# A change to a kernel

A Trainium2 kernel in Tile for eight cores. Each change is traced through the code before it is run; then its result is given, and at the end why.

## The inputs

From the reference program:

~~~python
kernel_name = 'mk_prb_d1_jaxref_r4_431418'
~~~

The reference program's inputs, by name, type and shape, before any split over the cores:

~~~text
L0_attn_hidden_states: bfloat16 [8, 512, 512]
L0_attn_w_q: bfloat16 [512, 512]
L0_attn_w_kv: bfloat16 [64, 512]
L0_attn_w_proj: bfloat16 [512, 512]
L0_attn_b_proj: bfloat16 [512]
L0_ffn_gate_w: bfloat16 [32, 512]
L0_ffn_gate_bias: bfloat16 [32]
L0_ffn_fc1_w: bfloat16 [256, 512]
L0_ffn_fc2_w: bfloat16 [512, 256]
L0_ffn_w1: bfloat16 [32, 256, 256]
L0_ffn_w2: bfloat16 [32, 256, 256]
L0_ffn_shared_up_w: bfloat16 [1024, 512]
L0_ffn_shared_down_w: bfloat16 [512, 1024]
~~~

## The kernel

This version passes the check below. Parts that the changes do not touch are left out, as marked.

~~~python
import numpy as np
import ml_dtypes
import concourse.tile as tile
import concourse.bass as bass
from concourse import mybir
from concourse.dve_ops import TENSOR_MUL_SAT, TENSOR_TENSOR_REDUCE_ADD_MIN
from concourse.libnrt import (PhysicalAddress, get_dma_mask_from_physical,
                              logical_to_physical_core_id)
F32 = mybir.dt.float32
BF = mybir.dt.bfloat16
FP16 = mybir.dt.float16
U16 = mybir.dt.uint16
U32 = mybir.dt.uint32
I32 = mybir.dt.int32
AF = mybir.ActivationFunctionType
ALU = mybir.AluOpType
AX = mybir.AxisListType
NBF = ml_dtypes.bfloat16
def input_shard_spec():
    return {"L0_attn_hidden_states": (("core_a", "core_b", "hbm"), None, None)}
def _tables():
    d = 32
# ... lines 23 to 33 left out
    tb = np.stack([cq, sq, ck, sk], 1)
    return np.ascontiguousarray(
        tb.reshape(4, 128, 4, 32).transpose(1, 0, 2, 3)).astype(np.float32)
def kernel(tc, ins, outs):
    nc = tc.nc
    x = ins["L0_attn_hidden_states"][0]
    W = {k[3:]: v for k, v in ins.items()}
    of = outs[0].rearrange("b s f -> (b s) f")
    E = mybir.EngineType
# ... lines 43 to 59 left out
    with tc.sbuf_pool(name="s", bufs=1) as sp, tc.psum_pool(name="pa", bufs=1) as pa:
        def T(shape, dt, name, bufs=1, tag=None):
            return sp.tile(shape, dt, name=name, bufs=bufs, tag=tag or name)
        def PS(name, shape=(128, 512), dt=F32, tag="mm", bufs=None, pool=pa):
            bufs = bufs or {"mm": 2}.get(tag, 1)
            return pool.tile(list(shape), dt, name=name, tag=tag, bufs=bufs)
        man = tc.manual_schedule(engines={E.PE, E.Activation, E.DVE, E.SP, E.Pool})
        man.__enter__()
        def tload(dst, src):
            return nc.sync.dma_start_transpose(out=dst, in_=src)
        def loadT(name, src, cols, **kw):
            t = T([128, cols // 128, src.shape[0]], BF, name, **kw)
            tload(t[:], src)
            return t
        xs = T([128, 4, 512], BF, "xs")
        for b in range(4):
            (nc.sync if b < 2 else nc.scalar).dma_start(out=xs[:, b, :], in_=x[b * 128:(b + 1) * 128, :])
        xT = loadT("xT", x, 512, tag="b4")
        gT = loadT("gT", W["ffn_gate_w"][:, :], 512)
# ... lines 79 to 82 left out
        cht = cct[:, 1280:1464].bitcast(FP16)
        idn, tri = cbt[:, 0:128], cbt[:, 128:256]
        gbias = T([128, 32], BF, "gbias")
        nc.scalar.dma_start(out=gbias[:],
# ... lines 87 to 123 left out
        def wnext(n):
            for _ in range(n):
                next(wl, None)
        wnext(3)
        gsc = T([128, 4, 8], F32, "gsc")
# ... lines 129 to 156 left out
        nc.vector.scalar_tensor_tensor(nb[:], mv[:, :, 0], -1.0, rs[:], op0=ALU.mult, op1=ALU.mult)
        pb1_cm = tc.psum_pool(name="pb1", bufs=1)
        pb1 = pb1_cm.__enter__()
        GA = lambda name, shape, dt=F32: PS(name, shape, dt, tag="ga", bufs=2, pool=pb1)
        pg = GA("pg", (128, 5, 32))
        for c in range(4):
            nc.tensor.matmul(pg[:, 4, :], lhsT=ones[:], rhs=gT[:, c, :], start=(c == 0), stop=False,
                             skip_group_check=True)
        for b in range(4):
            for c in range(4):
                nc.tensor.matmul(pg[:, b, :], lhsT=xT[:, c, b * 128:(b + 1) * 128], rhs=gT[:, c, :],
                                 start=False, stop=(b == 3 and c == 3), skip_group_check=True)
        bce = lambda ap: ap.unsqueeze(2).broadcast_to([128, 4, 32])
        lg = T([128, 4, 32], F32, "lg")
# ... lines 171 to 173 left out
        def normv(b):
            if b < 2:
                nc.scalar.activation(xn[:, b, :], xs[:, b, :], AF.Identity, bias=nb[:, b:b + 1], scale=rs[:, b:b + 1])
            else:
                nc.vector.tensor_scalar(xn[:, b, :], xs[:, b, :], mv[:, b, 0:1], rs[:, b:b + 1],
                                        op0=ALU.subtract, op1=ALU.mult)
        def norm(b):
            if b < 2:
                normv(b)
            pt = PS(f"xt{b}", (128, 4, 128), BF, tag="q", bufs=2, pool=pb1)
            for c in range(4):
                nc.tensor.transpose(pt[:, c, :], xn[:, b, c * 128:(c + 1) * 128], idn)
            return pt
        xt = {}
        for b in (2, 3):
# ... lines 189 to 196 left out
        for b in range(4):
            if b > 1:
                xt[b] = norm(b)
            nc.scalar.copy(xnT[:, :, b * 128:(b + 1) * 128], xt[b][:])
        nc.vector.tensor_scalar(sg[:], sg[:], 1.0, None, op0=ALU.add)
        nc.vector.reciprocal(sg[:], sg[:])
# ... lines 203 to 206 left out
        def up(i, tag, ev=True):
            p = upp[i] = PS(f"up{i}", tag=tag, pool=pa if tag != "pp" else psp)
            for c in range(4):
                nc.tensor.matmul(p[:], lhsT=upT[:, c, i * 128:(i + 1) * 128], rhs=xnT[:, c, :],
                                 start=(c == 0), stop=(c == 3))
            if ev:
                up_out(i)
        def up_out(i):
            p = upp[i]
            if i > 5:
                nc.vector.tensor_scalar(hs[:, i, :], p[:], 0.0, None, op0=ALU.max)
            else:
                nc.scalar.activation(hs[:, i, :], p[:], AF.Relu)
        def sq(i, dve):
            if dve:
                nc.vector.tensor_tensor(hs[:, i, :], hs[:, i, :], hs[:, i, :], ALU.mult)
            else:
                nc.scalar.activation(hs[:, i, :], hs[:, i, :], AF.Square)
        pk = PS("pk", (128, 4, 64), tag="mm")
        for b in range(4):
            for c in range(4):
                nc.tensor.matmul(pk[:, b, :], lhsT=xnT[:, c, b * 128:(b + 1) * 128], rhs=wkvT[:, c, :],
                                 start=(b == 0 and c == 0), stop=(b == 3 and c == 3), skip_group_check=True)
        kf = T([128, 4, 32], F32, "kf")
        nc.scalar.copy(kf[:], pk[:, :, 0:32])
        nc.scalar.copy(vaug[:, :, 0:32], pk[:, :, 32:64])
        pq, qf = {}, {}
        def qproj(b):
            pq[b] = PS(f"pq{b}", tag="q", pool=pb1, bufs=2)
            for c in range(4):
                nc.tensor.matmul(pq[b][:], lhsT=xnT[:, c, b * 128:(b + 1) * 128], rhs=wqT[:, c, :],
                                 start=(c == 0), stop=(c == 3))
            tag = "pb" if b in (0, 3) else "pT"
            qf[b] = T([128, 16, 32], BF if b < 3 else F32, f"qf{b}", 3, tag)
            nc.scalar.copy(qf[b][:].rearrange("p h d -> p (h d)"), pq[b][:])
        qproj(0)
        t8 = T([128, 16, 8], F32, "t8")
# ... lines 244 to 256 left out
        pr = GA("pr", (128, 5, 4))
        nc.tensor.matmul(pr[:, 0:4, :], lhsT=tri, rhs=sel[:], start=True, stop=False, skip_group_check=True)
        for b in range(3):
            nc.tensor.matmul(pr[:, b + 1:4, :], lhsT=ones[:],
                             rhs=sel[:, b:b + 1, :].broadcast_to([128, 3 - b, 4]),
                             start=False, stop=False, skip_group_check=True)
        for b in range(4):
            nc.tensor.matmul(pr[:, 4, :], lhsT=ones[:], rhs=sel[:, b, :], start=False, stop=(b == 3),
                             skip_group_check=True)
        qproj(3)
        xlp = T([128, 512, 2], BF, "xlp")
        def xlat(l):
            p = PS(f"xl{l}", tag=f"y{l}")
            for c in range(4):
                nc.tensor.matmul(p[:], lhsT=fc1T[:, c, l * 128:(l + 1) * 128], rhs=xnT[:, c, :],
                                 start=(c == 0), stop=(c == 3))
            nc.scalar.copy(xlp[:, :, l], p[:])
        xlat(0)
        qkT = T([128, 4, 5, 128], BF, "qkT")
# ... lines 276 to 281 left out
        for b in range(4):
            pl.tensor_tensor(qk[b][:, 512:640].rearrange("p (j d) -> p j d", j=4),
                             k1[:, 0, b:b + 1, :].broadcast_to([128, 4, 32]),
                             k1[:, 1, b:b + 1, :].broadcast_to([128, 4, 32]), ALU.add)
        def rotary_ops(b, eng):
            dt, tb = (BF, tabh) if b < 3 else (F32, tab)
            q1 = T([128, 16, 32], dt, f"q1{b}", 3, "t")
            q2 = T([128, 16, 32], dt, f"q2{b}", 3, "h")
            pv = qf[b]
            bc = lambda k, lo, hi: tb[:, b, k, lo:hi].unsqueeze(1).broadcast_to([128, 16, hi - lo])
            yield eng.tensor_tensor(q1[:], pv[:], bc(0, 0, 32), ALU.mult)
            yield eng.tensor_tensor(q2[:, :, 0:16], pv[:, :, 16:32], bc(1, 0, 16), ALU.mult)
            yield eng.tensor_tensor(q2[:, :, 16:32], pv[:, :, 0:16], bc(1, 16, 32), ALU.mult)
            yield eng.tensor_tensor(qk[b][:, 0:512].rearrange("p (h d) -> p h d", d=32), q1[:], q2[:], ALU.add)
        def rotary(b, eng):
            for _ in rotary_ops(b, eng):
                pass
        def flip(b):
            tload(qkT[:, b], qk[b][:])
        rotary(3, nc.gpsimd)
        regs, shp, py, hh = {}, {}, {}, {}
        def load_counts(*engines):
            for en in engines:
                _, regs[en] = nc.values_load_multi_w_load_instructions(
                    cnti[0:1, 0:4], engines=[en], min_val=1, max_val=512,
                    skip_runtime_bounds_check_because="counts of 512 tokens, at least 1")
        def shapes():
            for g in range(4):
                n_pe, n_act, n_dve = regs[E.PE][g], regs[E.Activation][g], regs[E.DVE][g]
                sp1, sp2 = nc.tensor.shape_register(2 * g), nc.tensor.shape_register(2 * g + 1)
                nc.tensor.move_shape([sp1, sp2], [[(1, n_pe)], [(2, n_pe)]])
                sa1, sa2, sa3 = (nc.scalar.shape_register(3 * g + i) for i in range(3))
                nc.scalar.move_shape([sa1, sa2, sa3], [[(1, n_act), (512, 2)], [(1, n_act)], [(2, n_act)]])
                sv = (nc.vector.shape_register(2 * g), nc.vector.shape_register(2 * g + 1))
                nc.vector.move_shape(list(sv), [[(1, n_dve)], [(2, n_dve)]])
                shp[g] = (sp1, sp2, sa1, sa2, sa3, sv)
# ... lines 318 to 327 left out
        a16 = T([128, 16, 16], FP16, "a16")
        a16r = T([128, 16, 8, 16], FP16, "a16r", 3, "pT")
        nc.vector.tensor_scalar(gneg[:], gm[:, :, 0:4], -2e30, -1e30, op0=ALU.not_equal, op1=ALU.mult)
        nc.vector.tensor_tensor(msb[:].rearrange("p b (g k) -> p b g k", g=4),
# ... lines 332 to 365 left out
        nc.vector.tensor_tensor(xpos[:].rearrange("p g b j -> p b g j"),
                                cht[:, 176:184].unsqueeze(1).unsqueeze(1).broadcast_to([128, 4, 4, 8]),
                                v[:].unsqueeze(3).broadcast_to([128, 4, 4, 8]), ALU.mult)
        pw = [PS(f"pw{l}", (128, 4, 128), BF, tag="mm") for l in range(2)]
        for l in range(2):
            for b in range(4):
                nc.tensor.transpose(pw[l][:, b, :], sw[:, l, b, :], idn)
            (nc.vector.tensor_copy, nc.scalar.copy)[l](swT[:, :, l], pw[l][:].rearrange("p b t -> p (b t)"))
        pi = GA("pi", (128, 128))
        for b in range(4):
            for g in range(4):
                nc.tensor.matmul(pi[:, g * 32:(g + 1) * 32],
                                 lhsT=a16r[:, b * 4 + g].rearrange("p a b -> p (a b)"),
                                 rhs=b16[:, b * 4 + g, :], start=(b == 0 and g == 0), stop=(b == 3 and g == 3),
                                 skip_group_check=True)
        qproj(1)
        qproj(2)
        r0 = rotary_ops(0, nc.vector)
        for g in range(4):
            nc.vector.tensor_copy(idw[32 * g:32 * g + 32, 0:32], pi[32 * g:32 * g + 32, g * 32:(g + 1) * 32])
        nc.vector.tensor_copy(idx[:, 0:128], pi[:])
        for _ in r0:
            pass
        flip(0)
        wnext(1)
        load_counts(E.PE, E.Activation)
        pc = GA("pc", (128, 128))
        nc.tensor.matmul(pc[:], lhsT=cht[:, 48:176], rhs=xpos[:].rearrange("p g b j -> p (g b j)"),
                         start=True, stop=True)
        up(0, "y0")
        up(1, "y1")
        nc.vector.tensor_scalar(cidx[:, :, 0:32], pc[:].rearrange("p (g c) -> p g c", g=4), 512.0, None, op0=ALU.add)
        rotary(1, nc.vector)
        flip(1)
        rotary(2, nc.vector)
        xg = T([128, 4, 516, 2], BF, "xg")
        swg = T([128, 516, 2], BF, "swg")
        nc.gpsimd.indirect_copy(out=swg[:].rearrange("p s l -> p (s l)").bitcast(F32),
                                data=swT[:].rearrange("p s l -> p (s l)").bitcast(F32),
                                idxs=idw[:, 0:33], i_know_this_is_slow=True)
        rw = [swg] + [T([128, 512, 2], BF, f"rw{a}") for a in range(1, 4)]
        for a in range(1, 4):
            nc.sync.dma_start(out=rw[a][0:128:32], in_=swg[a:128:32, 0:512, :])
        flip(2)
        flip(3)
        wnext(1)
        for g in range(4):
            nc.gpsimd.indirect_copy(out=xg[:, g].rearrange("p s l -> p (s l)").bitcast(F32),
                                    data=xlp[:].rearrange("p s l -> p (s l)").bitcast(F32),
                                    idxs=idx[:, g * 32:g * 32 + 33], i_know_this_is_slow=True)
        swb = []
        for g in range(4):
            for a in range(4):
                t = T([128, 512, 2], BF, f"swb{g}{a}", 6, "swb")
                nc.gpsimd.partition_broadcast(t[:].rearrange("p s l -> p (s l)"),
                                              rw[a][32 * g:32 * g + 1, 0:512, :].rearrange("p s l -> p (s l)"))
                swb.append(t)
        nc.gpsimd.tensor_tensor(warm[:], warm[:], warm[:], ALU.add)
        pb1_cm.__exit__(None, None, None)
        projT = T([128, 4, 512], BF, "projT", 1, "xnT")
        ps_cm = tc.psum_pool(name="pb2", bufs=1, reuse_waits="tile")
        psp = ps_cm.__enter__()
        on = T([128, 4, 512], BF, "on", 1, "xnon")
        oT = T([128, 4, 4, 128], BF, "oT", 1, "wqT")
        def scores(*units):
            jobs = []
            for m in units:
                B, j = bs[m // 4], m % 4
                nm = f"s{B.b}_{B.n}_{j}"
                B.ps[j] = PS(nm, tag="y1") if B.late and j == 0 else PS(nm, tag="s", bufs=3, pool=psp)
                jobs.append([(B, j, u) for u in range(B.U)])
            for i in range(4):
                for job in jobs:
                    for B, j, u in job[i:i + 1]:
                        nk = B.nk
                        nc.tensor.matmul(B.ps[j][:, u * nk:(u + 1) * nk],
                                         lhsT=qkT[32 * j:32 * j + 32, B.b, B.n * B.U + u, :],
                                         rhs=qkT[32 * j:32 * j + 32, 0:B.b + 1, 4, :], start=True, stop=True)
        class Batch:
            def __init__(self, b, n):
                self.b, self.n, self.nk = b, n, 128 * (b + 1)
                self.U = {0: 4, 1: 2, 2: 1, 3: 1}[b]
                self.late = b == 2 and n > 0
                self.ps, self.pbs, self.pTs = {}, {}, {}
            def softmax(self, j):
                U, nk = self.U, self.nk
                if self.late:
                    i = (self.n * 4 + j) % 4
                    pb = self.pbs[j] = T([128, 1, nk], BF, f"pb{self.b}{self.n}{j}", 1,
                                         ("w1T10", "w1T11", "w2T00", "w2T01")[i])
                else:
                    if j == 0:
                        self.pb = T([128, U, 4, nk], BF, f"pb{self.b}{self.n}", 3, "pb")
                    pb = self.pb[:, :, j, :]
                ms = []
                for u in range(U):
                    s1 = self.ps[j][:, u * nk:(u + 1) * nk]
                    nmx = T([128, 1], F32, f"nmx{self.b}{self.n}{u}{j}", 8, "nmx")
                    nc.vector.custom_op(TENSOR_TENSOR_REDUCE_ADD_MIN, out=s1, in0=s1,
                                        in1=cbt[:, 768 - nk:768], s0=3e38, s1=-1.0,
                                        accum_out=nmx[:])
                    ms.append((s1, nmx))
                    if u < U - 1:
                        yield
                for u, (s1, nmx) in enumerate(ms):
                    nc.scalar.activation(pb[:, u, :], s1, AF.Exp, bias=nmx[:], scale=-1.0)
            def flip_pe(self, j, eng):
                t = self.pTs[j] = T([128, 3, 128], BF, f"pT{self.b}{self.n}{j}", 1,
                                    ("w2T10", "w2T11", "w1T20", "w1T21", "w2T20", "w2T21", "w1T30", "w1T31")[
                                                 (self.n * 4 + j) % 8])
                p = PS(f"fl{self.b}{self.n}{j}", (128, 3, 128), BF, tag="mm")
                for kb in range(3):
                    nc.tensor.transpose(p[:, kb, :], self.pbs[j][:, 0, kb * 128:(kb + 1) * 128], idn)
                eng(t[:], p[:])
            def flip(self):
                b, n, U = self.b, self.n, self.U
                self.pT = T([128, U * 4, b + 1, 128], BF, f"pT{b}{n}", 3, "pT")
                nc.sync.dma_start_transpose(out=self.pT[:].rearrange("p h k q -> p (h k) q"),
                                            in_=self.pb[:].rearrange("p u j k -> p (u j k)"))
            def av(self, w=0, heads=None):
                b, n, U = self.b, self.n, self.U
                u0, u1 = 2 * w, min(2 * w + 2, U)
                nh = 4 * (u1 - u0)
                heads = range(nh) if heads is None else heads
                if heads[0] == 0:
                    self.po = PS(f"po{b}{n}{w}", (128, nh, 33), tag="pp", pool=psp)
                po = self.po
                for h in heads:
                    for kb in range(b + 1):
                        nc.tensor.matmul(po[:, h, :], lhsT=self.pTs[h][:, kb, :] if self.late
                                         else self.pT[:, u0 * 4 + h, kb, :], rhs=vaug[:, kb, :],
                                         start=(h == 0 and kb == 0), stop=(h == nh - 1 and kb == b),
                                         skip_group_check=True)
            def av_out(self, w=0):
                b, n, U, po = self.b, self.n, self.U, self.po
                u0, u1 = 2 * w, min(2 * w + 2, U)
                nh = 4 * (u1 - u0)
                rc = T([128, 8], F32, f"rc{b}{n}{w}", 2, "rc")
                nc.vector.reciprocal(rc[:, 0:nh], po[:, :, 32])
                h0 = (n * U + u0) * 4
                nc.vector.tensor_tensor(
                    on[:, b, h0 * 32:(h0 + nh) * 32].rearrange("p (h d) -> p h d", d=32), po[:, :, 0:32],
                    rc[:, 0:nh].unsqueeze(2).broadcast_to([128, nh, 32]), ALU.mult)
            def out_t(self, cs):
                b = self.b
                pt = self.pt = PS(f"ot{b}{self.n}", (128, 4, 128), BF, tag="pp", pool=psp)
                for c in cs:
                    nc.tensor.transpose(pt[:, c, :], on[:, b, c * 128:(c + 1) * 128], idn)
            def out_c(self, cs):
                nc.scalar.copy(oT[:, self.b, cs[0]:cs[-1] + 1], self.pt[:, cs[0]:cs[-1] + 1, :])
        def ffn1(x_):
            g, e = divmod(x_, 8)
            sp1, sp2, sa1, sa2, sa3, sv = shp[g]
            o = (e % 4) * 256
            t = T([128, 2, 512], BF, f"t{x_}", 3, "t")
            h = hh[x_] = T([128, 2, 512], BF, f"h{x_}", 3, "h")
            for i in range(2):
                if i:
                    yield
                p = PS(f"u{x_}{i}")
                for l in range(2):
                    nc.tensor.matmul(p[:].shape_from_register(sp1),
                                     lhsT=w1T[g][e // 4][:, l, o + i * 128:o + i * 128 + 128],
                                     rhs=xg[:, g, 0:512, l].shape_from_register(sp2),
                                     start=(l == 0), stop=(l == 1))
                nc.vector.custom_op(TENSOR_MUL_SAT, out=t[:, i, :].shape_from_register(sv[0]),
                                    in0=p[:].shape_from_register(sv[0]),
                                    in1=swb[4 * g + e // 2][:, 0:512, e % 2].shape_from_register(sv[1]),
                                    s0=3e38, s1=0.0)
            nc.scalar.activation(h[:].shape_from_register(sa1), t[:].shape_from_register(sa1), AF.Square)
        def ffn2(x_):
            g, e = divmod(x_, 8)
            sp1, sp2, sa1, sa2, sa3, sv = shp[g]
            o = (e % 4) * 256
            if e == 0:
                py[g] = [PS(f"py{g}{l}", tag=f"y{l}") for l in range(2)]
            for l in range(2):
                for i in range(2):
                    nc.tensor.matmul(py[g][l][:].shape_from_register(sp1),
                                     lhsT=w2T[g][e // 4][:, i, o + l * 128:o + l * 128 + 128],
                                     rhs=hh[x_][:, i, :].shape_from_register(sp1),
                                     start=(e == 0 and i == 0), stop=(e == 7 and i == 1))
        def yout(g):
            sp1, sp2, sa1, sa2, sa3, sv = shp[g]
            nc.scalar.activation(yg[g][:, 0:512, 0].shape_from_register(sa3),
                                 py[g][0][:].shape_from_register(sa2), AF.Copy)
            if g < 3:
                nc.scalar.activation(yg[g][:, 0:512, 1].shape_from_register(sa3),
                                     py[g][1][:].shape_from_register(sa2), AF.Copy)
            else:
                nc.vector.tensor_copy(yg[g][:, 0:512, 1].shape_from_register(sv[1]),
                                      py[g][1][:].shape_from_register(sv[0]))
        acc = [T([128, 2, 512], F32, f"acc{i}", 1, f"w1T0{i}") for i in range(2)]
        dn = {}
        def down(b, half):
            if half == 0:
                dn[b] = PS(f"dn{b}", tag="pp", pool=psp) if b != 2 else PS("out2", tag="y0")
            p = dn[b]
            for c in range(4 * half, 4 * half + 4):
                nc.tensor.matmul(p[:], lhsT=hs[:, c, b * 128:(b + 1) * 128], rhs=downT[:, c, :],
                                 start=(c == 0), stop=(c == 7 and b != 2))
        def down_out(b):
            nc.vector.tensor_tensor(acc[b // 2][:, b % 2, :], dn[b][:], xs[:, b, :], ALU.add)
        def bias(b):
            nc.gpsimd.tensor_tensor(acc[b // 2][:, b % 2, :], acc[b // 2][:, b % 2, :], bpr[:], ALU.add)
        yab = T([128, 2, 516, 2], BF, "yab", 1, "b4")
        ylT = T([128, 512, 2], BF, "ylT", 1, "xlp")
        def gather(g):
            nc.gpsimd.indirect_copy(out=yab[:, g % 2].rearrange("p s l -> p (s l)").bitcast(F32),
                                    data=yg[g][:].rearrange("p s l -> p (s l)").bitcast(F32),
                                    idxs=cidx[:, g, 0:33], i_know_this_is_slow=True)
        def join(g):
            a = yab[:, 0, 0:512, :] if g == 1 else ylT[:]
            (nc.vector if g > 1 else nc.gpsimd).tensor_tensor(ylT[:], a, yab[:, g % 2, 0:512, :], ALU.add)
        outp = {}
        def proj(b, cs=range(4), stop=False):
            if b not in outp:
                outp[b] = PS(f"out{b}", tag="y1" if b == 3 else "mm")
            for c in cs:
                nc.tensor.matmul(outp[b][:], lhsT=oT[:, b, c, :], rhs=projT[:, c, :], start=(c == 0 and b != 2),
                                 stop=stop)
        tok = T([128, 1], F32, "tok")
        gath = [nc.dram_tensor(f"gath{b}", [8, 128, 512], BF) for b in range(4)]
        order = (0, 1, 3, 2)
        def fc2(b, stop=True):
            for c in range(2):
                nc.tensor.matmul(outp[b][:], lhsT=ylT[:, b * 128:(b + 1) * 128, c], rhs=fc2T[:, c, :],
                                 start=False, stop=(stop and c == 1))
        def finish(b):
            nc.vector.tensor_tensor(xs[:, b, :], outp[b][:], xs[:, b, :] if b == 2 else acc[b // 2][:, b % 2, :],
                                    ALU.add)
            nc.sync.dma_start(out=of[b * 128:(b + 1) * 128, :], in_=xs[:, b, :])
        bs = [Batch(0, 0)] + [Batch(1, n) for n in range(2)] + [Batch(2, n) for n in range(4)] + \
             [Batch(3, n) for n in range(4)]
        ALL = (0, 1, 2, 3)
        def flip_late(m):
            bs[m // 4].flip_pe(m % 4, nc.vector.tensor_copy if m in (24, 26) else nc.scalar.copy)
        def step(m, k, mid=None):
            B, j = (-1, -1) if m is None else divmod(m, 4)
            sm = iter(()) if m is None else bs[B].softmax(j)
            f1 = iter(()) if k is None else ffn1(k)
            next(sm, None)
            if mid is not None:
                mid()
            next(f1, None)
            for _ in sm:
                pass
            for _ in f1:
                pass
            if j == 3 and not bs[B].late:
                bs[B].flip()
        scores(0, 1)
        up(2, "mm", False)
        step(0, None)
        up_out(2)
        up(3, "mm")
        up(4, "y0")
        scores(2, 3)
        step(1, None)
        load_counts(E.DVE)
        shapes()
        up(5, "y1")
        up(6, "pp", False)
        up(7, "y0", False)
        step(2, None)
        step(3, None)
        up_out(6)
        up_out(7)
        scores(28, 4)
        wnext(2)
        pe_, out_ = {}, {}
        for i, k in enumerate((14, 15, 19, 20, 23, 24)):
            pe_[k] = (lambda i=i: down((0, 1, 3)[i // 2], i % 2))
            if i % 2:
                out_[k + 1] = (lambda i=i: down_out((0, 1, 3)[i // 2]))
        def plan_av(k, B, w=0):
            pe_[k] = lambda: bs[B].av(w)
            out_[k + 1] = lambda: bs[B].av_out(w)
        plan_av(4, 0, 0)
        plan_av(6, 0, 1)
        pe_[8] = lambda: bs[0].out_t(ALL)
        out_[9] = lambda: bs[0].out_c(ALL)
        plan_av(10, 7)
        plan_av(17, 1)
        plan_av(21, 8)
        plan_av(26, 9)
        for k in range(32):
            c = k // 4
            m = (28 + 2 * c, 4 + c, 29 + 2 * c, None)[k % 4]
            early = k % 8 == 1 and k > 1
            if early:
                ffn2(k - 2)
                yout(k // 8 - 1)
            step(m, k, out_.get(k))
            if k == 0:
                scores(29)
            if m is None:
                if k < 31:
                    scores(30 + 2 * c, 5 + c, 31 + 2 * c)
                else:
                    scores(12, 13, 14)
                if k in (7, 11):
                    for i in range(k - 7, k - 3):
                        sq(i, i % 2 == 1)
            if k in pe_:
                pe_[k]()
            if k > 1 and not early:
                ffn2(k - 2)
            if k % 2 == 1:
                wnext(1)
            if k == 20:
                gather(0)
                gather(1)
                join(1)
                bias(0)
            if k == 28:
                gather(2)
                bias(1)
                bias(3)
        wnext(30)
        def out2():
            outp[2] = dn[2]
            nc.tensor.matmul(outp[2][:], lhsT=ones[0:1, :], rhs=bpr[0:1, :], start=False, stop=False)
            fc2(2, False)
        ffn2(30)
        step(12, None)
        step(13, None)
        join(2)
        ffn2(31)
        yout(3)
        gather(3)
        nc.gpsimd.memset(tok[:], 0.0)
        scores(15, 16)
        step(14, None)
        step(15, None)
        proj(0)
        scores(17, 18)
        bs[2].av()
        join(3)
        bs[2].av_out()
        fc2(0)
        bs[2].out_t(ALL)
        step(16, None)
        down(2, 0)
        step(17, None)
        bs[2].out_c(ALL)
        scores(19, 20)
        flip_late(16)
        step(18, None)
        finish(0)
        flip_late(17)
        bs[10].av()
        proj(1)
        step(19, None)
        bs[10].av_out()
        scores(21, 22)
        flip_late(18)
        bs[10].out_t(ALL)
        fc2(1)
        step(20, None)
        bs[10].out_c(ALL)
        finish(1)
        flip_late(19)
        bs[3].av()
        down(2, 1)
        step(21, None)
        bs[3].av_out()
        scores(23, 24)
        flip_late(20)
        bs[3].out_t((0,))
        step(22, None)
        bs[3].out_c((0,))
        flip_late(21)
        bs[4].av()
        out2()
        step(23, None)
        bs[4].av_out()
        scores(25, 26)
        flip_late(22)
        bs[4].out_t((1,))
        proj(2, (0,))
        step(24, None)
        bs[4].out_c((1,))
        flip_late(23)
        proj(2, (1,))
        step(25, None)
        scores(27)
        flip_late(24)
        bs[5].av()
        proj(3, (0, 1))
        step(26, None)
        bs[5].av_out()
        flip_late(25)
        bs[5].out_t((2,))
        proj(3, (2, 3))
        step(27, None)
        bs[5].out_c((2,))
        flip_late(26)
        bs[6].av(0, (0, 1, 2))
        proj(2, (2,))
        flip_late(27)
        fc2(3)
        bs[6].av(0, (3,))
        bs[6].av_out()
        finish(3)
        bs[6].out_t((3,))
        bs[6].out_c((3,))
        proj(2, (3,), True)
        finish(2)
        ps_cm.__exit__(None, None, None)
        man.__exit__(None, None, None)
        with tc.collective(replica_groups=[list(range(8))], shared_outs=[g[:] for g in gath] + [tok[:]], sems=4) as cc:
            for arm in tc.SwitchCoreId([mybir.EngineType.Pool], n=512):
                rank = arm.logical % 8
                root = logical_to_physical_core_id(arm.logical - rank, arm.node_id_4 & 1, trn_type="TRN2")
                if rank:
                    pad = PhysicalAddress.from_phys(root, node_id=arm.node_id_4)
                    mask = get_dma_mask_from_physical(arm.pa.phys, root)
                    for b in order:
                        cc.remote_dma(gath[b][rank], xs[:, b, :], remote_sem=cc.sems[b],
                                      pid=pad.pnc, routing_id=pad.rid, dma_engine_mask=mask)
                else:
                    tot = 0
                    cc.wait_entry_barrier(synchronizes=[g[:] for g in gath])
                    for r in range(1, 8):
                        ph = logical_to_physical_core_id(arm.logical + r, arm.node_id_4 & 1, trn_type="TRN2")
                        tot += bin(get_dma_mask_from_physical(ph, root)).count("1")
                    for b in order:
                        cc.wait_inc(cc.sems[b], tot, acquire=[gath[b][:]])
                        nc.gpsimd.dma_start(out=outs[0][1:8, b * 128:(b + 1) * 128, :], in_=gath[b][1:8])
~~~

## The check

Each version is built for the chip and then run in the instruction-level simulator with its race detector on. The run must end, and the outputs must be finite and agree with the reference within bounds. A version can fail by a data race, a semaphore race, a deadlock, NaN or inf, wrong values, a read of memory that it has not written, or a refusal by the build. The simulator fills memory that was never written with NaN and refuses most reads of bytes that still belong to an earlier tile. Tile gives a tile its slot at its first write; tiles of one tag take their slots in the order in which the code first writes them, while other ready work may be reordered; a deadlock over slots is found when the kernel is built.

## Change 1, to the kernel above

~~~diff
--- before.py
+++ after.py
@@ -427,12 +427,16 @@
         psp = ps_cm.__enter__()
         on = T([128, 4, 512], BF, "on", 1, "xnon")
         oT = T([128, 4, 4, 128], BF, "oT", 1, "wqT")
-        def scores(*units):
+        def bank(name, tag, shape=(128, 512), dt=F32):
+            if tag == "s":
+                return PS(name, shape, dt, "s", 3, psp)
+            return PS(name, shape, dt, tag, pool=psp if tag == "pp" else pa)
+        def scores(*units, tags=None):
             jobs = []
-            for m in units:
+            for i, m in enumerate(units):
                 B, j = bs[m // 4], m % 4
                 nm = f"s{B.b}_{B.n}_{j}"
-                B.ps[j] = PS(nm, tag="y1") if B.late and j == 0 else PS(nm, tag="s", bufs=3, pool=psp)
+                B.ps[j] = bank(nm, tags[i] if tags else "y1" if B.late and j == 0 else "s")
                 jobs.append([(B, j, u) for u in range(B.U)])
             for i in range(4):
                 for job in jobs:
@@ -441,22 +445,17 @@
                         nc.tensor.matmul(B.ps[j][:, u * nk:(u + 1) * nk],
                                          lhsT=qkT[32 * j:32 * j + 32, B.b, B.n * B.U + u, :],
                                          rhs=qkT[32 * j:32 * j + 32, 0:B.b + 1, 4, :], start=True, stop=True)
+        late = [0]
         class Batch:
             def __init__(self, b, n):
                 self.b, self.n, self.nk = b, n, 128 * (b + 1)
                 self.U = {0: 4, 1: 2, 2: 1, 3: 1}[b]
                 self.late = b == 2 and n > 0
-                self.ps, self.pbs, self.pTs = {}, {}, {}
+                self.ps, self.pbs, self.pTs, self.pfs = {}, {}, {}, {}
             def softmax(self, j):
-                U, nk = self.U, self.nk
-                if self.late:
-                    i = (self.n * 4 + j) % 4
-                    pb = self.pbs[j] = T([128, 1, nk], BF, f"pb{self.b}{self.n}{j}", 1,
-                                         ("w1T10", "w1T11", "w2T00", "w2T01")[i])
-                else:
-                    if j == 0:
-                        self.pb = T([128, U, 4, nk], BF, f"pb{self.b}{self.n}", 3, "pb")
-                    pb = self.pb[:, :, j, :]
+                U, nk, b2 = self.U, self.nk, self.b == 2
+                if not self.late and j == 0:
+                    self.pb = T([128, U, 4, nk], BF, f"pb{self.b}{self.n}", 3, "pb")
                 ms = []
                 for u in range(U):
                     s1 = self.ps[j][:, u * nk:(u + 1) * nk]
@@ -465,30 +464,37 @@
                                         in1=cbt[:, 768 - nk:768], s0=3e38, s1=-1.0,
                                         accum_out=nmx[:])
                     ms.append((s1, nmx))
-                    if u < U - 1:
+                    if u < U - 1 or b2:
                         yield
+                if self.late:
+                    pb = self.pbs[j] = T([128, 1, nk], BF, f"pb{self.b}{self.n}{j}", 1,
+                                         ("w1T10", "w1T11", "w2T00", "w2T01")[late[0] % 4])
+                    late[0] += 1
+                else:
+                    pb = self.pb[:, :, j, :]
                 for u, (s1, nmx) in enumerate(ms):
                     nc.scalar.activation(pb[:, u, :], s1, AF.Exp, bias=nmx[:], scale=-1.0)
-            def flip_pe(self, j, eng):
-                t = self.pTs[j] = T([128, 3, 128], BF, f"pT{self.b}{self.n}{j}", 1,
-                                    ("w2T10", "w2T11", "w1T20", "w1T21", "w2T20", "w2T21", "w1T30", "w1T31")[
-                                                 (self.n * 4 + j) % 8])
-                p = PS(f"fl{self.b}{self.n}{j}", (128, 3, 128), BF, tag="mm")
+            def flip_pe(self, j, tag):
+                p = self.pfs[j] = bank(f"fl{self.b}{self.n}{j}", tag, (128, 3, 128), BF)
                 for kb in range(3):
                     nc.tensor.transpose(p[:, kb, :], self.pbs[j][:, 0, kb * 128:(kb + 1) * 128], idn)
-                eng(t[:], p[:])
+            def flip_out(self, j, eng):
+                tag = ("w2T10", "w2T11", "w1T20", "w1T21", "w2T20", "w2T21", "w1T30", "w1T31", "w2T30", "w2T31",
+                       "t", "t")[self.n * 4 + j - 4]
+                t = self.pTs[j] = T([128, 3, 128], BF, f"pT{self.b}{self.n}{j}", 3 if tag == "t" else 1, tag)
+                eng(t[:], self.pfs[j][:])
             def flip(self):
                 b, n, U = self.b, self.n, self.U
                 self.pT = T([128, U * 4, b + 1, 128], BF, f"pT{b}{n}", 3, "pT")
                 nc.sync.dma_start_transpose(out=self.pT[:].rearrange("p h k q -> p (h k) q"),
                                             in_=self.pb[:].rearrange("p u j k -> p (u j k)"))
-            def av(self, w=0, heads=None):
+            def av(self, w=0, heads=None, tag="pp"):
                 b, n, U = self.b, self.n, self.U
                 u0, u1 = 2 * w, min(2 * w + 2, U)
                 nh = 4 * (u1 - u0)
                 heads = range(nh) if heads is None else heads
                 if heads[0] == 0:
-                    self.po = PS(f"po{b}{n}{w}", (128, nh, 33), tag="pp", pool=psp)
+                    self.po = bank(f"po{b}{n}{w}", tag, (128, nh, 33))
                 po = self.po
                 for h in heads:
                     for kb in range(b + 1):
@@ -506,9 +512,9 @@
                 nc.vector.tensor_tensor(
                     on[:, b, h0 * 32:(h0 + nh) * 32].rearrange("p (h d) -> p h d", d=32), po[:, :, 0:32],
                     rc[:, 0:nh].unsqueeze(2).broadcast_to([128, nh, 32]), ALU.mult)
-            def out_t(self, cs):
+            def out_t(self, cs, tag="pp"):
                 b = self.b
-                pt = self.pt = PS(f"ot{b}{self.n}", (128, 4, 128), BF, tag="pp", pool=psp)
+                pt = self.pt = bank(f"ot{b}{self.n}", tag, (128, 4, 128), BF)
                 for c in cs:
                     nc.tensor.transpose(pt[:, c, :], on[:, b, c * 128:(c + 1) * 128], idn)
             def out_c(self, cs):
@@ -557,11 +563,11 @@
                                       py[g][1][:].shape_from_register(sv[0]))
         acc = [T([128, 2, 512], F32, f"acc{i}", 1, f"w1T0{i}") for i in range(2)]
         dn = {}
-        def down(b, half):
-            if half == 0:
-                dn[b] = PS(f"dn{b}", tag="pp", pool=psp) if b != 2 else PS("out2", tag="y0")
-            p = dn[b]
-            for c in range(4 * half, 4 * half + 4):
+        def down(b, part, parts=2):
+            if part == 0:
+                dn[b] = bank(f"dn{b}", "pp" if b != 2 else "y0")
+            p, w = dn[b], 8 // parts
+            for c in range(w * part, w * part + w):
                 nc.tensor.matmul(p[:], lhsT=hs[:, c, b * 128:(b + 1) * 128], rhs=downT[:, c, :],
                                  start=(c == 0), stop=(c == 7 and b != 2))
         def down_out(b):
@@ -578,9 +584,9 @@
             a = yab[:, 0, 0:512, :] if g == 1 else ylT[:]
             (nc.vector if g > 1 else nc.gpsimd).tensor_tensor(ylT[:], a, yab[:, g % 2, 0:512, :], ALU.add)
         outp = {}
-        def proj(b, cs=range(4), stop=False):
+        def proj(b, cs=range(4), stop=False, tag="mm"):
             if b not in outp:
-                outp[b] = PS(f"out{b}", tag="y1" if b == 3 else "mm")
+                outp[b] = bank(f"out{b}", tag)
             for c in cs:
                 nc.tensor.matmul(outp[b][:], lhsT=oT[:, b, c, :], rhs=projT[:, c, :], start=(c == 0 and b != 2),
                                  stop=stop)
@@ -598,8 +604,16 @@
         bs = [Batch(0, 0)] + [Batch(1, n) for n in range(2)] + [Batch(2, n) for n in range(4)] + \
              [Batch(3, n) for n in range(4)]
         ALL = (0, 1, 2, 3)
-        def flip_late(m):
-            bs[m // 4].flip_pe(m % 4, nc.vector.tensor_copy if m in (24, 26) else nc.scalar.copy)
+        def flip_pe(m, tag):
+            bs[m // 4].flip_pe(m % 4, tag)
+        def flip_out(m, eng):
+            bs[m // 4].flip_out(m % 4, eng)
+        def ttr(m):
+            sms[m] = bs[m // 4].softmax(m % 4)
+            next(sms[m])
+        def ex(m):
+            next(sms[m], None)
+        sms = {}
         def step(m, k, mid=None):
             B, j = (-1, -1) if m is None else divmod(m, 4)
             sm = iter(()) if m is None else bs[B].softmax(j)
@@ -683,10 +697,9 @@
                 bias(1)
                 bias(3)
         wnext(30)
-        def out2():
+        def bias2():
             outp[2] = dn[2]
             nc.tensor.matmul(outp[2][:], lhsT=ones[0:1, :], rhs=bpr[0:1, :], start=False, stop=False)
-            fc2(2, False)
         ffn2(30)
         step(12, None)
         step(13, None)
@@ -696,80 +709,112 @@
         gather(3)
         nc.gpsimd.memset(tok[:], 0.0)
         scores(15, 16)
-        step(14, None)
-        step(15, None)
-        proj(0)
-        scores(17, 18)
-        bs[2].av()
+        ttr(14)
+        ttr(15)
+        ex(14)
+        ex(15)
+        bs[3].flip()
+        proj(0, (0, 1), tag="mm")
+        ttr(16)
+        down(2, 0, 4)
+        ex(16)
+        scores(17, 18, tags=("s", "pp",))
+        down(2, 1, 4)
+        ttr(18)
+        ttr(17)
+        scores(19, 20, tags=("mm", "s",))
+        proj(0, (2, 3))
+        ex(18)
+        down(2, 2, 4)
+        bs[2].av(tag="s")
         join(3)
+        ex(17)
+        ttr(20)
+        ttr(19)
+        fc2(0)
+        flip_pe(16, "y1")
+        ex(20)
         bs[2].av_out()
-        fc2(0)
-        bs[2].out_t(ALL)
-        step(16, None)
-        down(2, 0)
-        step(17, None)
+        scores(27, tags=("pp",))
+        flip_out(16, nc.scalar.copy)
+        flip_pe(17, "s")
+        flip_pe(18, "s")
+        finish(0)
+        bs[10].av(tag="s")
+        flip_out(17, nc.scalar.copy)
+        flip_out(18, nc.vector.tensor_copy)
+        bs[2].out_t(ALL, "y1")
+        ex(19)
+        bs[10].av_out()
+        scores(21, 22, tags=("s", "mm",))
+        ttr(22)
         bs[2].out_c(ALL)
-        scores(19, 20)
-        flip_late(16)
-        step(18, None)
-        finish(0)
-        flip_late(17)
-        bs[10].av()
-        proj(1)
-        step(19, None)
-        bs[10].av_out()
-        scores(21, 22)
-        flip_late(18)
-        bs[10].out_t(ALL)
+        down(2, 3, 4)
+        ttr(27)
+        ttr(21)
+        scores(23, 24, tags=("mm", "s",))
+        ttr(24)
+        ex(22)
+        flip_pe(19, "y1")
+        proj(1, (0, 1), tag="s")
+        flip_out(19, nc.vector.tensor_copy)
+        ex(27)
+        ttr(23)
+        flip_pe(20, "mm")
+        proj(1, (2, 3))
+        ex(21)
         fc2(1)
-        step(20, None)
+        ex(24)
+        flip_pe(22, "pp")
+        flip_pe(27, "y1")
+        ex(23)
+        flip_out(20, nc.vector.tensor_copy)
+        finish(1)
+        bs[3].av(tag="s")
+        bs[10].out_t(ALL, "s")
+        flip_pe(23, "mm")
+        flip_out(27, nc.scalar.copy)
         bs[10].out_c(ALL)
-        finish(1)
-        flip_late(19)
-        bs[3].av()
-        down(2, 1)
-        step(21, None)
+        flip_pe(21, "s")
         bs[3].av_out()
-        scores(23, 24)
-        flip_late(20)
-        bs[3].out_t((0,))
-        step(22, None)
+        bs[4].av(tag="y1")
+        flip_out(21, nc.scalar.copy)
+        scores(25, 26, tags=("mm", "s",))
+        flip_out(22, nc.vector.tensor_copy)
+        proj(3, (0, 1), tag="s")
+        flip_out(23, nc.scalar.copy)
+        proj(3, (2, 3))
+        ttr(25)
+        flip_pe(24, "mm")
+        ttr(26)
+        ex(25)
+        fc2(3)
+        bs[3].out_t((0,), "mm")
+        flip_out(24, nc.scalar.copy)
+        bias2()
+        bs[4].av_out()
+        bs[5].av(tag="pp")
+        fc2(2, False)
+        ex(26)
+        finish(3)
+        bs[5].av_out()
+        flip_pe(26, "y1")
+        flip_pe(25, "mm")
         bs[3].out_c((0,))
-        flip_late(21)
-        bs[4].av()
-        out2()
-        step(23, None)
-        bs[4].av_out()
-        scores(25, 26)
-        flip_late(22)
-        bs[4].out_t((1,))
+        flip_out(25, nc.vector.tensor_copy)
+        bs[4].out_t((1,), "s")
+        flip_out(26, nc.scalar.copy)
+        bs[6].av(0, (0, 1, 2), "s")
+        bs[6].av(0, (3,))
         proj(2, (0,))
-        step(24, None)
+        bs[5].out_t((2,), "mm")
         bs[4].out_c((1,))
-        flip_late(23)
         proj(2, (1,))
-        step(25, None)
-        scores(27)
-        flip_late(24)
-        bs[5].av()
-        proj(3, (0, 1))
-        step(26, None)
-        bs[5].av_out()
-        flip_late(25)
-        bs[5].out_t((2,))
-        proj(3, (2, 3))
-        step(27, None)
+        bs[6].av_out()
+        bs[6].out_t((3,), "y1")
         bs[5].out_c((2,))
-        flip_late(26)
-        bs[6].av(0, (0, 1, 2))
+        bs[6].out_c((3,))
         proj(2, (2,))
-        flip_late(27)
-        fc2(3)
-        bs[6].av(0, (3,))
-        bs[6].av_out()
-        finish(3)
-        bs[6].out_t((3,))
-        bs[6].out_c((3,))
         proj(2, (3,), True)
         finish(2)
         ps_cm.__exit__(None, None, None)
~~~

### Trace

1. Hunks in order.
   - `bank` maps tag "s" to psp with 3 bufs, "pp" to psp with 1, anything else to pa. `scores` gains `tags`.
   - `softmax` yields after the reduce whenever b == 2. A late pb is now allocated at the exp, by a running `late[0]`.
   - `flip_pe` is split: transposes into `pfs`, then `flip_out` copies. pT tags grow by w2T30, w2T31 and "t" twice.
   - `av`, `out_t`, `proj` take tags; `down` takes parts.
   - `ttr`/`ex` helpers; `out2` becomes `bias2` plus a separate `fc2(2, False)`.
   - The tail from `scores(15, 16)` on is reordered.

2. Does the generator change disturb `step`? For b = 3, U = 1, so `u < U - 1 or b2` is false and `next(sm)` runs through the exp as before. For b = 0 and 1 the yields are unchanged. For `step(12)`, `next` stops after the reduce and `for _ in sm` issues the exp. pb of bs[3] is allocated at j == 0 and read as `self.pb` later. `ttr(14)` and `ttr(15)` then `ex` both finish before `bs[3].flip()`, so all four columns are written. The hunk closes.

3. Manual schedule: each engine follows code order, so a slot wait is safe if the previous holder's last access stands earlier in the code. Tag "y1" (1 slot): s16, freed by ex16; fl16, freed by flip_out16; ot of bs[2], freed by `bs[2].out_c`; fl19, by flip_out19; fl27, by flip_out27; po of bs[4], by `bs[4].av_out`; fl26, by flip_out26; ot of bs[6]. Each release precedes the next first write: for example `bs[2].out_c(ALL)` comes before `flip_pe(19, "y1")`, and `flip_out(27` before `bs[4].av(tag="y1")`. No cycle on y1.

4. Tag "pp" (1 slot): the last loop user is po of bs[9], drained at k = 27. Then s18 (ex18), s27 (`scores(27, tags=("pp",))` is after ex18), fl22 (after ex27), po of bs[5] (after flip_out22). Tag "y0": dn[2], after `yout(3)` read py30, held to `finish(2)`; nobody else asks for y0. Both are acyclic.

5. Tag "mm" (2 slots, A and B), where a hang is most likely: outp0 A, s19 B, s22 A (after `finish(0)`), s23 B (after ex19), fl20 A (ex22 is earlier), fl23 B (ex23 is earlier), s25 A (flip_out20 is earlier), fl24 B (flip_out23 is earlier), ot of bs[3] A (ex25 is earlier), fl25 B (flip_out24 is earlier), ot of bs[5] A (`bs[3].out_c` is earlier). Every request finds its holder drained in code order.

6. Tag "s" (3 slots). Entering with s12 in 1, s13 in 2, s14 in 3: s15 1, s17 2, s20 3, po of bs[2] 1, fl17 2 (after ex17), fl18 3 (after ex20), po of bs[10] 1 (after `bs[2].av_out`), s21 2 (flip_out17), s24 3 (flip_out18), outp1 1 (`bs[10].av_out`), po of bs[3] 2 (ex21), ot of bs[10] 3 (ex24), fl21 1 (`finish(1)`), s26 2 (`bs[3].av_out`), outp3 3 (`bs[10].out_c`), ot of bs[4] 1 (flip_out21), po of bs[6] 2 (ex26). Each bracketed release stands earlier, so the tag drains throughout.

7. Could a late pb be overwritten before its transposes? ex order is 16, 18, 17, 20, 19, 22, 27, 21, 24, 23, 25, 26, on four tags in turn. ex19 reuses pb16 (flip_pe16 earlier), ex22 reuses pb18 (flip_pe18 earlier), ex27 reuses pb17, ex21 reuses pb20 (`flip_pe(20, "mm")` just above), ex24 reuses pb19, ex23 reuses pb22 (`flip_pe(22, "pp")` above), ex25 reuses pb27, ex26 reuses pb21 (`flip_pe(21, "s")` earlier). Tile orders each write behind those readers, and none lies ahead of its own release.

8. nmx has 8 slots. The ninth of the tail from 14 on is that of 27, needing the slot of 14, already read by ex14; the last, 26, needs the slot of 20, read by ex20. Closed.

9. pT tags: index n*4 + j - 4 runs from 0 for m = 16 to 11 for m = 27. 768 bytes per partition fit the 2 KiB "t" slots, whose bufs = 3 agrees with ffn1. Could a weight still be needed in w2T30 or w2T31? `ffn2(31)` is before the first flip_out. `wload` is left out, so the tag holding those weights is not printed; at worst the two names add 1.5 KiB, and no total can be formed.

10. Producers before readers. `bs[4].av` needs pTs 16 to 19: flip_out 16, 17, 18, 19 precede it. `bs[5].av` needs 20 to 23, the last being flip_out23, earlier. `bs[6].av` needs 24 to 27, the last flip_out26, immediately above. out_c of bs[3], bs[4], bs[5], bs[6] each precede proj(2) with c = 0, 1, 2, 3. `bs[2].out_c` precedes `proj(1, (0, 1)`; `bs[10].out_c` precedes proj(3). out_t with one column is read for that column only.

11. Accumulation groups. Does splitting or moving them lose a partial sum? The Trainium skill's PSUM page says a start matmul clears the written bits over its whole bank in the quadrants written. Each group holds its own tile, hence its own bank. dn[2] has start at c = 0 only, then parts 1, 2 and 3, `bias2`, fc2, and proj(2) with `c == 0 and b != 2` false; stop comes at proj(2, (3,), True). `outp[2]` is set in `bias2` before `fc2(2, False)`. outp0, outp1 and outp3 start at c = 0 and end in fc2, before finish. fc2(0) stands after `join(3)`, so ylT is complete. In `bs[6].av`, start is on h = 0 only across the two calls.

12. Legality: VectorE and ScalarE read bf16 PSUM into SBUF; the PSUM page allows any read dtype. po of 8 heads takes 8*33*4 = 1056 bytes, inside one bank. Two engines on one bank are kept apart by Tile within a tile, and live tiles never share a bank.

13. Weighing: no slot wait points forward, no tile is read before its writer, and sums keep a single start. The riskiest new access is ex21 writing w2T01 over pb20; `flip_pe(20, "mm")` ahead of it closes it. What remains is the unseen `wload` tags. The forecast is a pass.

Verdict before the run: it passes the check (chance of passing: 88 in 100).

### Result

The version passed the check.

## Why change 1 passed

A near version deadlocked:

~~~text
concourse.bass_interp.DeadlockException: Deadlock detected!
Tile pT233_1813 (needed by I-1814, InstTensorCopy from kernel.py::484) is waiting for a slot of tag 'w1T31' of pool 's' (bufs=1); all of that tag's slots are held by pT213_1762.
Tile po210_1823 (needed by I-1824, InstMatmult from kernel.py::500) is waiting for a slot of tag 'y1' of pool 'pa' (bufs=1); all of that tag's slots are held by fl233_1782.
If the tiles on a line above must be live at the same time, raise bufs= for their tag or give some of them another tag.
Core 0, ins I-1815, InstTensorCopy from kernel.py::520 deadlocked waiting for instruction I-1814, InstTensorCopy from kernel.py::484 to start in instruction I-1815
[cut]
~~~

From that version to this one (the hunks that bear on the fault; 3 others are left out):

~~~diff
--- before.py
+++ after.py
@@ -479,7 +480,7 @@
                     nc.tensor.transpose(p[:, kb, :], self.pbs[j][:, 0, kb * 128:(kb + 1) * 128], idn)
             def flip_out(self, j, eng):
-                t = self.pTs[j] = T([128, 3, 128], BF, f"pT{self.b}{self.n}{j}", 1,
-                                    ("w2T10", "w2T11", "w1T20", "w1T21", "w2T20", "w2T21", "w1T30", "w1T31")[
-                                        (self.n * 4 + j) % 8])
+                tag = ("w2T10", "w2T11", "w1T20", "w1T21", "w2T20", "w2T21", "w1T30", "w1T31", "w2T30", "w2T31",
+                       "t", "t")[self.n * 4 + j - 4]
+                t = self.pTs[j] = T([128, 3, 128], BF, f"pT{self.b}{self.n}{j}", 3 if tag == "t" else 1, tag)
                 eng(t[:], self.pfs[j][:])
             def flip(self):
~~~

The easiest place to break is `flip_out(27, nc.scalar.copy)`. It stands before `bs[4].av(tag="y1")`, the only reader of pT tiles 16 to 19.

In the near version the pT tag came from `(self.n * 4 + j) % 8`. Unit 19 gives 7 and unit 27 gives 15 % 8 = 7, so both take "w1T31", which has one slot. The message says so: pT233 waits for "w1T31", held by pT213. That slot is released by the matmuls of `bs[4].av`. Their output po210 waits for "y1", held by fl233, and fl233 is released only by the copy of `flip_out(27)`. Each waits on the other.

The version that passed indexes `[self.n * 4 + j - 4]`: unit 19 gets index 3, "w1T21", and unit 27 index 11, "t". The twelve pT tiles have ten one-slot tags plus two of the three "t" slots, so no pT waits for another pT's reader. `flip_out(27)` runs, y1 frees, and `bs[4].av` follows.

The rule, a tile waits for its tag's slot while an earlier tile holds it, comes from the message. The kernel before the change also used `% 8`, but there `flip_late(27)` came after `bs[4].av()`. The three other hunks between the two versions are not printed; the printed part of the message names no pb tile.

On a chip. No chip run of this version is shown, and a pass in the simulator leaves that open.

The trace in hindsight. The forecast was right. Step 3 came nearest to deciding it: it lists fl27 released by `flip_out(27` ahead of `bs[4].av(tag="y1")`, half of the cycle. Step 9 gives the new index as 0 to 11 but asks only about weights and bytes, not whether an early pT waits for a reader further on; the distinct tags are what closes that. Step 13 picks ex21 over pb20 as the riskiest access, where the near version's run points to the pT slot of unit 27. Step 9 rested on the left-out `wload` for the use of "w2T30" and "w2T31"; the pass settles that doubt for the checker.

To carry over. When a reordering issues one unit's copy ahead of the reader of an earlier unit, compute the slot tag of both units. If they share a one-slot tag, check that the reader does not itself wait for a bank which that copy frees.
